# A change to a kernel

A Trainium2 kernel in raw Bass. Each change is traced through the code before it is run; then its result is given, and at the end why.

## The inputs

The reference program's inputs, by name, type and shape:

~~~text
x: float32 [32, 256, 256]
condB_t: float32 [32]
itok_B_34_63: int32 [32]
fside_Bx16xSxS_0: float32 [32, 16, 256, 256]
condB_dt: float32 [32]
condB_gatescore: float32 [32]
mask_Bx1xSxS_bk0: bool [32, 1, 256, 256]
L0_cond_W1: float32 [128, 512]
L0_cond_b1: float32 [512]
L0_cond_W2: float32 [512, 512]
L0_cond_b2: float32 [512]
L0_cond_Wsc: float32 [512, 256]
L0_cond_bsc: float32 [256]
L0_cond_Wsh: float32 [512, 256]
L0_cond_bsh: float32 [256]
L0_cond_gamma: float32 [256, 256]
L0_cond_beta: float32 [256, 256]
L0_cond_W_in: float32 [256, 256]
L0_cond_b_in: float32 [256]
L0_cond_W_out: float32 [256, 256]
L0_cond_b_out: float32 [256]
L1_cond_W_ada: float32 [256, 512]
L1_cond_b_ada: float32 [512]
L1_cond_Wq: float32 [256, 256]
L1_cond_bq: float32 [256]
L1_cond_Wk: float32 [256, 256]
L1_cond_bk: float32 [256]
L1_cond_Wv: float32 [256, 256]
L1_cond_bv: float32 [256]
L1_cond_Wo: float32 [256, 256]
L1_cond_bo: float32 [256]
L1_cond_W1: float32 [256, 1024]
L1_cond_b1: float32 [1024]
L1_cond_W2: float32 [1024, 256]
L1_cond_b2: float32 [256]
L1_cond_g2: float32 [256]
L1_cond_beta2: float32 [256]
L2_cond_A_grid: float32 [2, 256, 256]
L2_cond_B_grid: float32 [3, 256, 256]
L3_cond_Wq: float32 [256, 256]
L3_cond_bq: float32 [256]
L3_cond_Wk: float32 [256, 256]
L3_cond_bk: float32 [256]
L3_cond_Wv: float32 [256, 256]
L3_cond_bv: float32 [256]
L3_cond_Wo: float32 [256, 256]
L3_cond_bo: float32 [256]
L3_cond_W1: float32 [256, 1024]
L3_cond_b1: float32 [1024]
L3_cond_W2: float32 [1024, 256]
L3_cond_b2: float32 [256]
L3_cond_gamma1: float32 [256]
L3_cond_beta1: float32 [256]
L3_cond_gamma2: float32 [256]
L3_cond_beta2: float32 [256]
~~~

## The kernel

This version passes the check below. Parts that the changes do not touch are left out, as marked.

~~~python
import math
from collections import namedtuple
from contextlib import ExitStack
import numpy as np
import concourse.bass as bass
from concourse import mybir
F32 = mybir.dt.float32
F32R = mybir.dt.float32r
BF16 = mybir.dt.bfloat16
FP16 = mybir.dt.float16
U8 = mybir.dt.uint8
I32 = mybir.dt.int32
ALU = mybir.AluOpType
ACT = mybir.ActivationFunctionType
AX = mybir.AxisListType
# ... lines 16 to 26 left out
ROWS = {n: i for i, n in enumerate(("b_out", "bv1", "bo1", "b21", "bv3", "bo3", "b23"))}
SQUARE = {n: 8192 + 512 * i for i, n in enumerate(("W_in", "W_out", "o1", "o3", "q1", "k1", "v1", "q3", "k3", "v3"))}
PERIOD = 64
S3 = 160
def begin(layer, b):
# ... lines 32 to 38 stand in the diff
    "n1_tanh": -58, "n1_gate": -56, "win": -49, "win_out": -45,
# ... lines 40 to 121 stand in the diff
class Lane:
    def __init__(self, engine):
        self.op, self.passed = engine, {}
    def wait_ge(self, sem, value):
        if value > self.passed.get(sem.name, 0):
            self.passed[sem.name] = value
            self.op.wait_ge(sem, value)
def build(nc, A, OUT, scr, NB=32):
    starts = sorted((begin(layer, b) + 4 * n, layer, b, n) for b in range(NB) for layer in (1, 3) for n in range(8))
    units = [Unit(D, layer, b, n) for D, (_, layer, b, n) in enumerate(starts)]
    number = {(u.layer, u.b, u.n): u.D for u in units}
    due = {piece: {} for piece in P}
    for piece in P:
# ... lines 135 to 139 left out
    def at(t, piece):
        return due[piece].get(t, [])
    def unit_at(t, piece):
        return due[piece].get(t, [])
    def steps(t, piece, n, apart):
        return [(b, i) for i in range(n) for b in at(t - apart * i, piece)]
    with ExitStack() as ctx:
        def sb(name, shape, dt=F32):
            return ctx.enter_context(nc.sbuf_tensor(name, shape, dt))
        def sems(names):
            return [ctx.enter_context(nc.semaphore(n)) for n in names.split()]
        def units_of(name, n):
            return [sb(f"{name}{i}", [128, 512]) for i in range(n)]
        Wf = sb("Wf", [128, 4 * 2048 + len(SQUARE) * 512])
        ident = sb("ident", [128, 128])
# ... lines 155 to 161 left out
        caus = sb("caus", [128, 256])
        mh = sb("mh", [128, 2])
        hs, hb = sb("hs", [128, 2, 32]), sb("hb", [128, 2, 32])
        dtb, gtb = sb("dtb", [128, 32]), sb("gtb", [128, 32])
        MU = [sb(f"MU{i}", [128, 512], U8) for i in range(2)]
        MN = sb("MN", [128, 512], BF16)
        BT = [sb(f"BT{i}", [128, 1024]) for i in range(4)]
# ... lines 169 to 182 stand in the diff
        bF, bM, bT_ = bank[0:3]
        bS, bP, bV = bank[3:5], bank[5:7], bank[7]
        d_cols, d_t, d_it, d_wc0, d_wc1, d_wc2, d_wc3, d_bada, d_gb, d_win, d_wout, d_sq, d_rows, d_sc, d_scr = sems(
            "d_cols d_t d_it d_wc0 d_wc1 d_wc2 d_wc3 d_bada d_gb d_win d_wout d_sq d_rows d_sc d_scr")
        d_w1, d_w3, d_G, d_sten = sems("d_w1 d_w3 d_G d_sten")
        d_x, d_xn, d_ab = sems("d_x d_xn d_ab")
        d_m, d_bt, d_st, d_out = sems("d_m0 d_m1"), sems("d_bt0 d_bt1 d_bt2 d_bt3"), sems("d_st0 d_st1"), sems("d_out0 d_out1")
        g_const, g_zero, v_set, a_set, p_set, v_cf, v_mv = sems("g_const g_zero v_set a_set p_set v_cf v_mv")
        v_n1, p_n1, g_n1, a_n1, p_win, a_win = sems("v_n1 p_n1 g_n1 a_n1 p_win a_win")
        v_n2, p_n2, g_n2, a_n2, p_wout, g_xb = sems("v_n2 p_n2 g_n2 a_n2 p_wout g_xb")
# ... lines 193 to 201 stand in the diff
        p_c3, a_c3, p_o3, v_t, g_t, p_t4, a_t4, p_w3, a_w3, a_ge, p_w4, v_o = sems(
            "p_c3 a_c3 p_o3 v_t g_t p_t4 a_t4 p_w3 a_w3 a_ge p_w4 v_o")
# ... lines 204 to 206 left out
        def row2(name):
            a = ROWS[name] * 256
            return rows[:, a:a + 256].unsqueeze(1).broadcast_to([128, 2, 256])
        def v2(t):
            return t[:, :].rearrange("p (a n) -> p a n", a=2)
# ... lines 212 to 217 left out
        def half(t, i):
            return t[:, i * 256:i * 256 + 256]
# ... lines 220 to 225 left out
        CW = [*AA, *BB, QU[3], QH[3], KU[3]]
# ... lines 227 to 233 left out
        eh = z1[:, 320:384]
        adar, adab = z2[0:32, :], z3[0:32, :]
# ... lines 236 to 242 stand in the diff
        def width(layer, q):
            return 128 if layer == 3 and q == 0 else 256
        def front_bank(layer, b):
# ... lines 246 to 251 stand in the diff
            return bM if layer == 1 else bT_
        def stack_done(D):
            return 144 * (D // 4 + 1)
        def score_of(D, q):
            return 2 * D + q + 1
        def bias_of(D, q, h):
# ... lines 258 to 263 stand in the diff
            S.op.dma_start(cols[:, :], A["cols"]).then_inc(d_cols, 16)
            def conditioning(sem, a, z):
                for i in range(a, z):
                    S.op.dma_start(CW[i][:, :], A["wc"][:, i * 512:i * 512 + 512]).then_inc(sem, 16)
            def square(sem, first, last):
                a, z = SQUARE[first], SQUARE[last] + 512
                S.op.dma_start(Wf[:, a:z], A["wf"][:, a:z]).then_inc(sem, 16)
            conditioning(d_wc0, 0, 1)
            S.op.dma_start(ti, A["itok"].unsqueeze(0).broadcast_to([128, 32])).then_inc(d_it, 16)
            conditioning(d_wc1, 1, 5)
            S.op.dma_start(XT[:, :], A["xT"][0]).then_inc(d_x, 16)
# ... lines 275 to 281 left out
            S.op.dma_start(rows[:, :], A["rows"].unsqueeze(0).broadcast_to([128, len(ROWS) * 256])).then_inc(d_rows, 16)
            S.op.dma_start(X[0][:, :], A["x"][0]).then_inc(d_xn, 16)
            square(d_sq, "o1", "v3")
            S.op.dma_start(dtb[:, :], A["dt"].unsqueeze(0).broadcast_to([128, 32])).then_inc(d_sc, 16)
            S.op.dma_start(gtb[:, :], A["gate"].unsqueeze(0).broadcast_to([128, 32])).then_inc(d_sc, 16)
            q3 = lambda t: t.rearrange("p (a n) -> p a n", a=2)
            for t in ticks:
                for b in at(t, "scr"):
                    if b == 0:
                        S.wait_ge(v_set, 48)
                        S.op.dma_start(scr[:, :], adar).then_inc(d_scr, 16)
# ... lines 293 to 298 stand in the diff
                        S.wait_ge(v_o, 2 * (b - 5) + 2)
                        S.op.dma_start(X[b % 5][:, :], A["x"][b]).then_inc(d_xn, 16)
                for b in at(t, "ld_ab"):
                    S.wait_ge(d_scr, 16)
                    S.wait_ge(g_x1, 7 * (b - 1) + 6)
                    S.op.dma_start(AB[:, :], scr[b, :].unsqueeze(0).broadcast_to([128, 512])).then_inc(d_ab, 16)
                for b in at(t, "ld_mask"):
                    S.wait_ge(g_mn, b - 1)
# ... lines 307 to 313 left out
                for u in unit_at(t, "stack"):
                    if u.n % 2 == 0:
                        J, j, x = u.D // 2, u.n // 2, u.layer
# ... lines 317 to 351 left out
        def gpsimd():
            G = Lane(nc.gpsimd)
            G.op.memset(ident[:, :], 0.0).then_inc(g_const, 1)
            G.op.memset(caus[:, :], 0.0).then_inc(g_const, 1)
            G.wait_ge(g_const, 1)
            G.op.affine_select(out=ident[:, :], in_=ident[:, :], compare_op=ALU.not_equal, fill=1.0, base=0,
                               pattern=[[-1, 128]], channel_multiplier=1).then_inc(g_const, 1)
            G.wait_ge(g_const, 2)
            G.op.affine_select(out=caus[:, 128:256], in_=caus[:, 128:256], compare_op=ALU.is_ge, fill=NEG, base=0,
                               pattern=[[-1, 128]], channel_multiplier=1).then_inc(g_const, 1)
# ... lines 362 to 368 stand in the diff
                G.wait_ge(sem, n + 1)
# ... lines 370 to 377 left out
            def split_lo(t, x):
                for b in at(t, f"q{x}_lo"):
                    G.wait_ge(a_q[x], 3 * b + 3)
                    G.op.tensor_tensor(f32r(QU[x]), QU[x][:, :], QH[x][:, :], ALU.subtract).then_inc(g_q[x], 1)
# ... lines 382 to 400 stand in the diff
                    G.wait_ge(g_bt, 8 * b)
                    G.op.tensor_scalar(MN[:, :], MU[b % 2][:, :], NEG, None, ALU.mult).then_inc(g_mn, 1)
                for u in unit_at(t, "mask_add"):
                    if u.layer == 1:
                        k = 8 * u.b + u.n
                        G.wait_ge(d_bt[k % 4], 16 * (k // 4 + 1))
                        G.wait_ge(g_mn, u.b + 1)
                        G.op.tensor_tensor(v2(BT[k % 4]), v2(BT[k % 4]), MN[:, :].unsqueeze(1).broadcast_to([128, 2, 512]),
                                           ALU.add).then_inc(g_bt, 1)
# ... lines 410 to 472 left out
        def vector():
# ... lines 474 to 479 left out
            def wrap(e0, k, y, n):
                c1, c2 = 6.28125, 0.00193500518798828125
# ... lines 482 to 647 left out
            def attention(t):
                for q in range(2):
                    for u in unit_at(t, f"bias{q}"):
                        D, x, w = u.D, u.layer, width(u.layer, q)
                        V.wait_ge(p_score, score_of(D, q))
                        V.wait_ge(p_flip, head_of(D - 3, 1))
                        if x == 1:
                            k = 8 * u.b + u.n
                            V.wait_ge(g_bt, k + 1)
                        else:
                            V.wait_ge(g_const, 4)
                        for h in range(2):
# ... lines 660 to 663 left out
                                plus = caus[:, 128:256] if q == 0 else caus[:, :]
# ... lines 665 to 694 stand in the diff
                    all_stats(XT, sm1, v_n1, 10 * b)
# ... lines 696 to 698 left out
                for b in at(t, "n1_center"):
                    V.wait_ge(p_wout, b)
                    all_center(XT, sm1, v_n1)
# ... lines 702 to 739 left out
                    token_stats(x, smx, v_x1, 5 * b + 1)
# ... lines 741 to 748 stand in the diff
                    V.wait_ge(p_o1, b + 1)
# ... lines 750 to 767 left out
            def stencil(t):
                p, m, w1, low, r = *AA[0:4], bM
# ... lines 770 to 840 left out
        def scalar():
# ... lines 842 to 850 left out
            def attention(t):
                for q in range(2):
                    for u in unit_at(t, f"exp{q}"):
                        w = width(u.layer, q)
                        for h in range(2):
# ... lines 856 to 867 stand in the diff
            def token_norm(x, out, s, sem):
                for i in range(2):
                    S.op.activation(half(out, i), half(x, i), ACT.Identity, scale=s[:, i:i + 1],
                                    bias=s[:, 2 + i:3 + i]).then_inc(sem, 1)
            def to_cols(out, ps, sem, scale, bias):
# ... lines 873 to 879 stand in the diff
                        if b > 0:
                            for j in (4, 6):
                                D = number[x, b - 1, j]
                                S.wait_ge(d_st[D // 2 % 2], stack_done(D))
# ... lines 884 to 902 stand in the diff
                    S.wait_ge(v_n1, 10 * b + 9)
                    S.op.activation(bF[:, :], FU[:, :], ACT.Tanh).then_inc(a_n1, 1)
                for b in at(t, "win_out"):
                    S.wait_ge(v_set, 21)
                    S.wait_ge(p_win, b + 1)
                    to_cols(FY, bF, a_win, lambda m: 1.0, lambda m: col("b_in", m))
                for b in at(t, "n2_tanh"):
                    S.wait_ge(v_n2, 10 * b + 9)
                    S.op.activation(bF[:, :], FU[:, :], ACT.Tanh).then_inc(a_n2, 1)
                for b in at(t, "x1_norm"):
                    S.wait_ge(g_x1, 7 * b + 4)
# ... lines 914 to 920 stand in the diff
                    S.wait_ge(p_c1, b + 1)
                    S.op.activation(MC[:, :], bM[:, :], ACT.Copy).then_inc(a_c1, 1)
                for b in at(t, "m1_norm"):
                    S.wait_ge(g_m1, 5 * b + 4)
                    S.wait_ge(p_o1, b + 1)
# ... lines 926 to 931 stand in the diff
                    S.wait_ge(v_s, 17 * b)
                    to_cols(AA[g], wide_bank(1, b, g), a_w1, lambda m: 1.0, lambda m: col("bf1", 2 * g + m))
                for b in at(t, "w1_gelu"):
                    for g in range(4):
                        S.wait_ge(a_w1, 8 * b + 2 * g + 2)
                        S.op.activation(AA[g][:, :], AA[g][:, :], ACT.Gelu_apprx_sigmoid).then_inc(a_h1, 1)
                for b in at(t, "m3_norm"):
                    S.wait_ge(g_m3, 5 * b + 4)
                    S.wait_ge(d_out[b % 2], 16 * (b // 2))
# ... lines 941 to 957 stand in the diff
                    to_cols(BB[g], wide_bank(3, b, g), a_w3, lambda m: 1.0, lambda m: col("bf3", 2 * g + m))
                    if b == NB - 1:
                        gelu(b, g)
                for b in at(t, "w3_gelu"):
                    if b < NB - 1:
                        for g in range(4):
                            gelu(b, g)
        def tensor():
            T = Lane(nc.tensor)
            def small(ps, n_out, n_k, weight, rhs):
                for m in range(n_out):
                    for k in range(n_k):
                        last = T.op.matmul(ps[:, m * 32:m * 32 + 32], weight(k, m), rhs(k), start=(k == 0), stop=(k == n_k - 1))
# ... lines 971 to 990 left out
            def ada_rows():
                T.wait_ge(d_wc3, 32)
                T.wait_ge(v_set, 42)
                for k in range(2):
                    last = T.op.matmul(bP[0][0:32, :], hc[:, 8 + k, :], CW[9 + k][:, :], start=(k == 0), stop=(k == 1))
                last.then_inc(p_set, 1)
            def lin_T(ps, name, x):
                a = SQUARE[name]
                for m in range(2):
                    for k in range(2):
                        last = T.op.matmul(half(ps, m), Wf[:, a + k * 256 + m * 128:a + k * 256 + m * 128 + 128], half(x, k),
                                           start=(k == 0), stop=(k == 1))
                return last
            def lin_N(ps, name, x):
                a = SQUARE[name]
                for m in range(2):
                    for k in range(2):
                        last = T.op.matmul(half(ps, m), x[:, k * 256 + m * 128:k * 256 + m * 128 + 128],
                                           Wf[:, a + k * 256:a + k * 256 + 256], start=(k == 0), stop=(k == 1))
                return last
            def turn(ps, x):
                for d in range(2):
                    for s in range(2):
                        last = T.op.transpose(ps[:, d * 256 + s * 128:d * 256 + s * 128 + 128],
                                              x[:, s * 256 + d * 128:s * 256 + d * 128 + 128], ident[:, :])
                return last
            def widen(ps, x, w, g):
                for f in range(2):
                    for d in range(2):
                        c = w * 2048 + d * 1024 + (2 * g + f) * 128
                        last = T.op.matmul(half(ps, f), Wf[:, c:c + 128], half(x, d), start=(d == 0), stop=(d == 1))
                return last
            def narrow(ps, x, w, g):
                for f in range(2):
                    for q in range(2):
                        c = w * 2048 + (2 * g + f) * 256
                        last = T.op.matmul(half(ps, q), x[:, f * 256 + q * 128:f * 256 + q * 128 + 128], Wf[:, c:c + 256],
# ... lines 1028 to 1030 left out
            def attention(t):
                for q in range(2):
                    for u in unit_at(t, f"score{q}"):
                        D, et, w = u.D, u.n % 2, width(u.layer, q)
                        i = D // 2 % 2
                        k2 = Ks[i][0:96, et * 512:et * 512 + 512].rearrange("p (h k) -> p h k", h=2)
                        T.wait_ge(d_st[i], stack_done(D))
                        T.wait_ge(v_bias, bias_of(D - 1, q, 1))
                        T.op.matmul(bS[q][:, 0:2 * w].rearrange("p (h k) -> p h k", h=2),
                                    Qs[i][0:96, et * 256 + q * 128:et * 256 + q * 128 + 128], k2[:, :, 0:w],
                                    start=True, stop=True).then_inc(p_score, 1)
# ... lines 1042 to 1071 stand in the diff
                    T.wait_ge(d_sq, 16)
                    if x == 1:
# ... lines 1074 to 1076 left out
                    lin_T(front_bank(x, b), f"q{x}", H).then_inc(p_q[x], 1)
                for b in at(t, f"k{x}"):
                    T.wait_ge(a_q[x], 3 * b + 2)
                    lin_T(front_bank(x, b), f"k{x}", H).then_inc(p_k[x], 1)
# ... lines 1081 to 1087 left out
            for t in ticks:
# ... lines 1089 to 1111 left out
                for b in at(t, "wout"):
                    T.wait_ge(v_n2, 10 * b + 10)
                    T.wait_ge(d_wout, 16)
                    lin_N(bF, "W_out", FU).then_inc(p_wout, 1)
                    if b == 0:
                        warm(WARM["wout"])
                for b in at(t, "t1"):
                    T.wait_ge(g_x1, 7 * b + 6)
# ... lines 1120 to 1126 stand in the diff
                for b in at(t, "o1"):
                    T.wait_ge(a_c1, b + 1)
                    lin_N(bM, "o1", MC).then_inc(p_o1, 1)
                for b in at(t, "t2"):
                    T.wait_ge(a_m1, 2 * b + 2)
                    turn(bM, MC).then_inc(p_t2, 1)
# ... lines 1133 to 1145 left out
                for b in at(t, "s_mm"):
# ... lines 1147 to 1149 left out
                    for q, up, low in ((0, 1, 0), (1, 2, 3)):
                        for n, (k, w) in enumerate(((up, AA[1]), (low, AA[3]))):
                            last = T.op.matmul(half(bM, q), Gm[:, 128 * k:128 * k + 128], half(w, q), start=False,
                                               stop=(n == 1), skip_group_check=True)
                    last.then_inc(p_s, 1)
                for b in at(t, "t3"):
                    T.wait_ge(a_m3, 2 * b + 2)
                    T.wait_ge(v_o, 2 * (b - 2) + 2)
                    if b == NB - 1:
                        T.wait_ge(v_v[1], NB)
# ... lines 1160 to 1166 stand in the diff
                        T.wait_ge(v_v[3], NB - 1)
                        T.wait_ge(v_o, 2 * b)
                    else:
                        T.wait_ge(v_s, 17 * NB)
# ... lines 1171 to 1183 stand in the diff
                    if b < NB - 1:
                        T.wait_ge(a_w3, 8 * b + 2 * g)
                    else:
                        T.wait_ge(v_v[3], NB)
                        if g > 1:
                            T.wait_ge(a_w3, 8 * b + 2 * g - 2)
                    widen(wide_bank(3, b, g), TN, 2, g).then_inc(p_w3, 1)
# ... lines 1191 to 1223 left out
    G = np.zeros((256, 256), f)
# ... lines 1225 to 1257 left out
        "G": np.concatenate([_tiles(np.ascontiguousarray(G.T)), _tiles(np.ascontiguousarray(G2.T))], axis=1),
# ... lines 1259 to 1274 left out
~~~

## The check

Each version is built for the chip and then run in the instruction-level simulator with its race detector on. The run must end, and the outputs must be finite and agree with the reference within bounds. A version can fail by a data race, a semaphore race, a deadlock, NaN or inf, wrong values, a read of memory that it has not written, or a refusal by the build. The simulator fills memory that was never written with NaN and refuses most reads of bytes that still belong to an earlier tile.

## Change 1, to the kernel above

~~~diff
--- before.py
+++ after.py
@@ -32,7 +32,7 @@
     return PERIOD * b + (S3 if layer == 3 else 0)
 P = {
     "score0": -2, "score1": 0, "bias0": 1, "bias1": 3, "exp0": 3, "exp1": 6, "flip0": 7, "flip1": 7,
-    "high0": 8, "high1": 8, "low0": 10, "low1": 10, "pv0": 12, "pv1": 12, "pvn": 15,
+    "ev0": 8, "ev1": 10, "pv": 13, "cx": 14, "ct": 16, "pvn": 17,
     "ld_bt": -14, "mask_add": -9, "stack": -10,
     "ld_x": -103, "ld_xn": -34, "ld_ab": -34, "ld_mask": -109, "mask": -25,
     "n1_stats": -81, "n1_ones": -68, "n1_sum": -66, "n1_center": -65, "n1_rstd": -66, "n1_scale": -60,
@@ -40,82 +40,80 @@
     "n2_stats": -39, "n2_ones": -39, "n2_sum": -38, "n2_center": -36, "n2_rstd": -36, "n2_scale": -34,
     "n2_tanh": -31, "n2_gate": -31, "xb": -33, "wout": -30, "x1": -28, "x1_rstd": -25, "x1_norm": -25,
     "ada": -23, "t1": -21, "t1_out": -20, "x1_bo": -3, "q1": -19, "q1_out": -17, "q1_lo": -13,
-    "k1": -17, "k1_out": -13, "k1_lo": -10, "v1": -13, "v1_out": -9, "v1_hi": -5, "v1_sub": 7, "v1_mid": 8,
-    "v1_lo": 10,
-    "c1": 44, "c1_out": 45, "o1": 45, "m1": 47, "m1_rstd": 47, "m1_norm": 53, "m1_b": 71, "t2": 54, "t2_out": 54,
+    "k1": -17, "k1_out": -13, "k1_lo": -10, "v1": -13, "v1_out": -9,
+    "c1": 46, "c1_out": 46, "o1": 47, "m1": 49, "m1_rstd": 49, "m1_norm": 53, "m1_b": 71, "t2": 54, "t2_out": 54,
     "w1": 57, "w1_out": 58, "w1_gelu": 66, "w2": 68, "f1": 74,
     "s_pm": 74, "s_b": 82, "s_r": 74, "s_rp": 79, "s_re": 91, "s_ha": 83, "s_w": 91, "s_ab": 92, "s_row": 92,
     "s_mm": 95, "s_f": 104,
     "ld_w1": -24, "ld_sten": -46, "ld_w3": -277, "coefs": -21,
     "film_a": -72, "film": -62, "adas": -57, "scr": -48,
     "m3": -41, "m3_rstd": -41, "m3_norm": -35, "t3": -34, "t3_out": -33, "y3": -25, "q3": -30, "q3_out": -25,
-    "q3_lo": -24, "k3": -25, "k3_out": -24, "k3_lo": -14, "v3": -22, "v3_out": -19, "v3_hi": -4, "v3_sub": 1,
-    "v3_mid": 9, "v3_lo": 10, "c3": 45, "c3_out": 45, "o3": 46, "m4": 49, "m4_rstd": 50, "m4_norm": 52, "m4_b": 65,
+    "q3_lo": -24, "k3": -25, "k3_out": -24, "k3_lo": -14, "v3": -22, "v3_out": -19,
+    "c3": 46, "c3_out": 46, "o3": 47, "m4": 49, "m4_rstd": 50, "m4_norm": 52, "m4_b": 65,
     "t4": 53, "t4_out": 54, "w3": 55, "w3_out": 57, "w3_gelu": 67, "w4": 69, "out": 75, "st_out": 77,
 }
 LATE = {
     "m3", "m3_rstd", "m3_norm", "t3", "t3_out", "y3", "q3", "q3_out", "q3_lo", "k3", "k3_out", "k3_lo", "v3",
-    "v3_out", "v3_hi", "v3_sub", "v3_mid", "v3_lo", "c3", "c3_out", "o3", "m4", "m4_rstd", "m4_norm", "m4_b", "t4",
+    "v3_out", "c3", "c3_out", "o3", "m4", "m4_rstd", "m4_norm", "m4_b", "t4",
     "t4_out", "w3", "w3_out", "w3_gelu", "w4", "out", "st_out",
 }
 ATTENTION = {
-    "score0", "score1", "bias0", "bias1", "exp0", "exp1", "flip0", "flip1", "high0", "high1", "low0", "low1",
-    "pv0", "pv1", "pvn", "ld_bt", "mask_add", "stack",
+    "score0", "score1", "bias0", "bias1", "exp0", "exp1", "flip0", "flip1", "ev0", "ev1",
+    "pv", "cx", "ct", "pvn", "ld_bt", "mask_add", "stack",
 }
 OWN = {
     -2: {
         "score0_3": -22, "score1_3": -20, "bias0_3": -21, "bias1_3": -18, "exp0_3": -17, "exp1_3": -14,
-        "flip0_3": -13, "flip1_3": -13, "high0_3": -11, "high1_3": -11, "low0_3": -11, "low1_3": -11, "pv0_3": -6,
-        "pv1_3": -6, "pvn_3": -4, "stack_3": -37, "m3": -55, "m3_rstd": -48, "m3_norm": -45, "t3": -45, "t3_out": -43,
+        "flip0_3": -13, "flip1_3": -13, "ev0_3": -11, "ev1_3": -11,
+        "pv_3": -6, "cx_3": -5, "ct_3": -4, "pvn_3": -3, "stack_3": -37, "m3": -55, "m3_rstd": -48, "m3_norm": -45, "t3": -45, "t3_out": -43,
         "y3": -29, "q3": -41, "q3_out": -37, "q3_lo": -32, "k3": -37, "k3_out": -36, "k3_lo": -30, "v3": -29,
-        "v3_out": -22, "v3_hi": -22, "v3_sub": -21, "v3_mid": -16, "v3_lo": -14, "c3": 51, "c3_out": 112, "o3": 121,
+        "v3_out": -22, "c3": 51, "c3_out": 112, "o3": 121,
         "m4": 141, "m4_rstd": 145, "m4_norm": 150, "m4_b": 282, "t4": 153, "t4_out": 155, "w3": 159, "w3_out": 162,
         "w3_gelu": 393, "w4": 558, "out": 663, "st_out": 1000,
     },
     -1: {
         "score0_3": 96, "score1_3": 97, "bias0_3": 99, "bias1_3": 99, "exp0_3": 100, "exp1_3": 100, "flip0_3": 101,
-        "flip1_3": 101, "high0_3": 103, "high1_3": 103, "low0_3": 103, "low1_3": 103, "pv0_3": 106, "pv1_3": 106,
-        "pvn_3": 110, "stack_3": 611, "c1": 43, "c1_out": 46, "o1": 47, "m1": 50, "m1_rstd": 51, "m1_norm": 55,
+        "flip1_3": 101, "ev0_3": 103, "ev1_3": 103, "pv_3": 106, "cx_3": 108, "ct_3": 109, "pvn_3": 110, "stack_3": 611, "c1": 46, "c1_out": 47, "o1": 48, "m1": 50, "m1_rstd": 51, "m1_norm": 55,
         "m1_b": 82, "t2": 57, "t2_out": 60, "w1": 61, "w1_out": 65, "w1_gelu": 71, "w2": 77, "f1": 83, "s_pm": 83,
         "s_b": 91, "s_r": 85, "s_rp": 86, "s_ha": 93, "s_w": 93, "s_ab": 93, "s_row": 93, "s_f": 98, "m3": -54,
         "m3_rstd": -48, "m3_norm": 18, "t3": 32, "t3_out": 52, "y3": 229, "q3": 54, "q3_out": 54, "q3_lo": 59,
-        "k3": 57, "k3_out": 76, "k3_lo": 76, "v3": 77, "v3_out": 81, "v3_hi": 85, "v3_sub": 90, "v3_mid": 102,
-        "v3_lo": 239, "c3": 151, "c3_out": 160, "o3": 279, "m4": 440, "m4_rstd": 503, "m4_norm": 507, "m4_b": 638,
+        "k3": 57, "k3_out": 76, "k3_lo": 76, "v3": 77, "v3_out": 81,
+        "c3": 151, "c3_out": 160, "o3": 279, "m4": 440, "m4_rstd": 503, "m4_norm": 507, "m4_b": 638,
         "t4": 578, "t4_out": 635, "w3": 638, "w3_out": 742, "w3_gelu": 910, "w4": 653, "out": 885, "st_out": 1135,
     },
     0: {
         "score0_1": 5, "score1_1": 7, "bias0_1": 7, "bias1_1": 9, "exp0_1": 10, "exp1_1": 11, "flip0_1": 11,
-        "flip1_1": 11, "high0_1": 13, "high1_1": 14, "low0_1": 14, "low1_1": 14, "pv0_1": 15, "pv1_1": 16,
-        "pvn_1": 18, "ld_bt_1": -2, "mask_add_1": 7, "stack_1": 5, "ld_x": -343, "ld_xn": -75, "ld_ab": -31,
+        "flip1_1": 11, "ev0_1": 13, "ev1_1": 14, "pv_1": 16, "cx_1": 17, "ct_1": 18, "pvn_1": 19, "ld_bt_1": -2, "mask_add_1": 7, "stack_1": 5, "ld_x": -343, "ld_xn": -75, "ld_ab": -31,
         "ld_mask": -78, "mask": -37, "n1_stats": -306, "n1_ones": -206, "n1_sum": -175, "n1_center": -70,
         "n1_rstd": -63, "n1_scale": -61, "n1_gate": -52, "win": -47, "win_out": -39, "n2_sum": -39, "n2_center": -39,
         "n2_rstd": -39, "n2_scale": -39, "n2_tanh": -39, "n2_gate": -38, "xb": -67, "wout": -33, "x1": -33,
         "x1_rstd": -31, "x1_norm": -31, "ada": -27, "t1": -26, "t1_out": -26, "x1_bo": 26, "q1": -26, "q1_out": -26,
-        "q1_lo": -25, "k1": -26, "k1_out": -26, "k1_lo": -16, "v1": -25, "v1_out": -16, "v1_hi": -9, "v1_sub": 8,
-        "v1_mid": 12, "v1_lo": 15, "c1": 46, "c1_out": 46, "o1": 47, "m1": 51, "m1_rstd": 56, "m1_norm": 59,
+        "q1_lo": -25, "k1": -26, "k1_out": -26, "k1_lo": -16, "v1": -25, "v1_out": -16,
+        "c1": 48, "c1_out": 48, "o1": 49, "m1": 51, "m1_rstd": 56, "m1_norm": 59,
         "m1_b": 72, "t2": 59, "t2_out": 59, "w1": 59, "w1_out": 59, "w1_gelu": 69, "w2": 72, "f1": 80, "s_pm": 86,
         "s_b": 88, "s_r": 88, "s_rp": 90, "s_re": 95, "s_ha": 95, "s_w": 96, "s_ab": 97, "s_row": 98, "s_mm": 100,
         "s_f": 105, "m3": -52, "m3_rstd": -52, "m3_norm": -51, "t3": -51, "t3_out": -47, "y3": -31, "q3": -38,
-        "q3_out": -38, "q3_lo": -30, "k3": -37, "k3_out": -31, "k3_lo": -25, "v3": -30, "v3_out": -25, "v3_hi": -20,
-        "v3_sub": 0, "v3_mid": 4, "c3": 44, "m4": 47, "m4_rstd": 47, "t4": 54, "w3_gelu": 66, "out": 76, "st_out": 84,
+        "q3_out": -38, "q3_lo": -30, "k3": -37, "k3_out": -31, "k3_lo": -25, "v3": -30, "v3_out": -25,
+        "c3": 46, "t4": 54, "w3_gelu": 66, "out": 76, "st_out": 84,
     },
     1: {
-        "score0_1": 1, "score1_1": 3, "bias0_1": 3, "exp0_1": 6, "flip0_1": 11, "flip1_1": 11, "high0_1": 12,
-        "high1_1": 12, "low0_1": 14, "low0_3": 9, "low1_1": 14, "pv0_1": 15, "pv1_1": 15, "pvn_1": 18, "ld_bt_1": -16,
+        "score0_1": 1, "score1_1": 3, "bias0_1": 3, "exp0_1": 6, "flip0_1": 11, "flip1_1": 11, "ev0_1": 12,
+        "ev1_1": 14, "pv_1": 15, "cx_1": 16, "ct_1": 17, "pvn_1": 18, "ld_bt_1": -16,
         "mask_add_1": 1, "stack_1": -13, "stack_3": -9, "ld_x": -72, "ld_xn": -57, "ld_ab": -28, "ld_mask": -62,
         "mask": -16, "n1_ones": -80, "n1_sum": -78, "n1_rstd": -75, "n1_tanh": -56, "win": -55, "win_out": -53,
         "n2_stats": -51, "n2_ones": -50, "n2_sum": -47, "n2_center": -43, "n2_rstd": -43, "n2_scale": -38,
         "n2_tanh": -33, "n2_gate": -33, "xb": -29, "x1_rstd": -26, "x1_norm": -24, "ada": -21, "t1": -18,
         "t1_out": -18, "x1_bo": 5, "q1": -17, "q1_out": -16, "q1_lo": -10, "k1": -11, "k1_out": -11, "k1_lo": -3,
-        "v1": -10, "v1_hi": -4, "v1_sub": 0, "v1_mid": 0, "v1_lo": 15, "m1": 48, "m1_rstd": 49, "m1_norm": 52,
+        "v1": -10, "m1": 48, "m1_rstd": 49, "m1_norm": 52,
         "m1_b": 55, "t2": 56, "t2_out": 58, "w1": 59, "w1_out": 64, "w1_gelu": 70, "w2": 72, "f1": 78, "s_pm": 80,
         "s_r": 80, "s_rp": 88, "s_ha": 97, "s_w": 100, "s_ab": 101, "s_row": 106, "s_mm": 106, "s_f": 108,
-        "m3_rstd": -35, "y3": 0, "q3_lo": -25, "k3_out": -23, "k3_lo": -7, "v3_hi": -19, "v3_sub": -18, "v3_mid": -14,
-        "v3_lo": -10, "m4_b": 71, "out": 77,
+        "m3_rstd": -35, "y3": 0, "q3_lo": -25, "k3_out": -23, "k3_lo": -7,
+        "m4_b": 71, "out": 77,
     },
 }
+SPLIT = {}
 def place(piece, b, NB, layer=""):
-    return OWN.get(b - NB, OWN.get(b, {})).get(piece + layer, P[piece])
+    return OWN.get(b - NB, OWN.get(b, {})).get(piece + layer, SPLIT.get(piece + layer, P[piece]))
 WARM = {"start": 24, "c1": 12, "adas": 12, "win": 6, "n2_ones": 16, "wout": 24, "v1": 18, "flip": 4,
         "v3": 16, "o3": 14}
 Unit = namedtuple("Unit", "D layer b n")
@@ -169,14 +167,14 @@
         Qs = [sb(f"Qs{i}", [128, 512], F32R) for i in range(2)]
         Ks = [sb(f"Ks{i}", [128, 1024], F32R) for i in range(2)]
         PB = units_of("PB", 6)
-        PH = [sb(f"PH{i}", [128, 512], FP16) for i in range(4)]
-        PO = [sb(f"PO{i}", [128, 512], FP16) for i in range(4)]
-        VP = {x: sb(f"VP{x}", [128, 2 * 16 * 52], BF16) for x in (1, 3)}
+        PT = units_of("PT", 6)
+        VW = {x: sb(f"VW{x}", [128, 2 * 16 * 32]) for x in (1, 3)}
+        ET = [sb(f"ET{i}", [128, 256]) for i in range(2)]
         mx = {x: sb(f"mx{x}", [128, 32]) for x in (1, 3)}
-        rd = sb("rd", [128, 128])
-        XT, FU, FY, AB, H1, MC, MB, HB, TC, TN = (sb(n, [128, 512]) for n in (
-            "XT", "FU", "FY", "AB", "H1", "MC", "MB", "HB", "TC", "TN"))
+        rd = sb("rd", [128, 16])
+        XT, FU, AB, H1, HB, TN = (sb(n, [128, 512]) for n in ("XT", "FU", "AB", "H1", "HB", "TN"))
         X, Y3, AA, BB = units_of("X", 5), units_of("Y3", 2), units_of("AA", 4), units_of("BB", 4)
+        FY, MB, MC = XT, TN, AA[3]
         QU, QH, KU, KH, CX = ({x: sb(f"{n}{x}", [128, 512]) for x in (1, 3)} for n in ("QU", "QH", "KU", "KH", "CX"))
         sm1, sm2, smx, smm, sme, sm3, smt = (sb(n, [128, 16]) for n in ("sm1", "sm2", "smx", "smm", "sme", "sm3", "smt"))
         bank = [ctx.enter_context(nc.psum_tensor(f"bank{i}", [128, 512], F32)) for i in range(8)]
@@ -193,9 +191,9 @@
         v_x1, g_x1, a_x1, p_t1, a_t1, a_m1, a_m3, a_m4 = sems("v_x1 g_x1 a_x1 p_t1 a_t1 a_m1 a_m3 a_m4")
         p_q, a_q, g_q = ({x: sems(f"{n}{x}")[0] for x in (1, 3)} for n in ("p_q", "a_q", "g_q"))
         p_k, a_k, g_k = ({x: sems(f"{n}{x}")[0] for x in (1, 3)} for n in ("p_k", "a_k", "g_k"))
-        p_v, v_v, a_v, g_v = ({x: sems(f"{n}{x}")[0] for x in (1, 3)} for n in ("p_v", "v_v", "a_v", "g_v"))
-        g_mn, g_bt, p_score, v_bias, a_exp, p_flip, a_high, v_low, p_pv, v_pvn = sems(
-            "g_mn g_bt p_score v_bias a_exp p_flip a_high v_low p_pv v_pvn")
+        p_v, v_v = ({x: sems(f"{n}{x}")[0] for x in (1, 3)} for n in ("p_v", "v_v"))
+        g_mn, g_bt, p_score, v_bias, a_exp, p_flip, a_ev, v_ev, p_pv, a_cx, p_ct, v_pvn = sems(
+            "g_mn g_bt p_score v_bias a_exp p_flip a_ev v_ev p_pv a_cx p_ct v_pvn")
         p_c1, a_c1, p_o1, v_m1, g_m1, p_t2, a_t2, p_w1, a_w1, a_h1, p_w2, v_f1 = sems(
             "p_c1 a_c1 p_o1 v_m1 g_m1 p_t2 a_t2 p_w1 a_w1 a_h1 p_w2 v_f1")
         g_s, v_s, d_row, p_s, v_m3, g_m3, p_t3, a_t3 = sems("g_s v_s d_row p_s v_m3 g_m3 p_t3 a_t3")
@@ -236,7 +234,7 @@
         ang0 = [Y3[0][:, 32 * j:32 * j + 32] for j in range(3)]
         ang12 = [Y3[0][:, 96 + 64 * j:96 + 64 * j + 64] for j in range(3)]
         th1, th2 = Y3[0][:, 288:416], Y3[0][:, 416:480]
-        sA1, sB1, sB2, sCE = TC, TN, CX[3], Y3[1]
+        sA1, sB1, sB2, sCE = PT[5], TN, CX[3], Y3[1]
         pi2 = math.pi / 2
         def blocks(layer):
             return [(0, 0), (0, 1), (1, 1)] if layer == 3 else [(0, 0), (0, 1), (1, 0), (1, 1)]
@@ -246,6 +244,8 @@
             return bF if layer == 1 or b == NB - 1 else bT_
         def tail_bank(b):
             return bT_ if b < NB - 1 else bM
+        def turned(b):
+            return BB[3] if b < NB - 1 else AA[3]
         def wide_bank(layer, b, g):
             if b == NB - 1:
                 return ((bM, bF) if layer == 1 else (bF, bM))[g % 2]
@@ -258,6 +258,10 @@
             return 4 * D + 2 * q + h + 1
         def head_of(D, h):
             return 2 * D + h + 1
+        def flipped(D, h):
+            return PT[(2 * D + h) % 6]
+        def flipped_free(D):
+            return (D - 3) // 2 + 1
         def loads():
             S = Lane(nc.sync)
             S.op.dma_start(tv[:, 0, :], A["t"].unsqueeze(0).broadcast_to([128, 32])).then_inc(d_t, 16)
@@ -293,6 +297,7 @@
                 for b in at(t, "ld_x"):
                     if b > 0:
                         S.wait_ge(v_n1, 10 * (b - 1) + 6)
+                        S.wait_ge(v_n2, 10 * (b - 1) + 6)
                         S.op.dma_start(XT[:, :], A["xT"][b]).then_inc(d_x, 16)
                 for b in at(t, "ld_xn"):
                     if b > 0:
@@ -362,7 +367,7 @@
             for x in (*Ks, *Qs):
                 G.op.memset(f32(x), 0.0).then_inc(g_zero, 1)
             for x in (1, 3):
-                G.op.memset(VP[x][:, :], 1.0).then_inc(g_zero, 1)
+                G.op.memset(VW[x][:, :], 1.0).then_inc(g_zero, 1)
             G.wait_ge(v_set, 2)
             def rstd(v, out, sem, n):
                 G.op.tensor_scalar(out, v, -1.0, EPS, ALU.mult, ALU.add).then_inc(sem, 1)
@@ -382,19 +387,6 @@
                 for b in at(t, f"k{x}_lo"):
                     G.wait_ge(a_k[x], 3 * b + 3)
                     G.op.tensor_tensor(f32r(KU[x]), KU[x][:, :], KH[x][:, :], ALU.subtract).then_inc(g_k[x], 1)
-                H = H1 if x == 1 else HB
-                for b in at(t, f"v{x}_sub"):
-                    for s in range(2):
-                        vs = VP[x][:, s * 832:s * 832 + 832].rearrange("p (h c) -> p h c", c=52)
-                        us = half(H, s).rearrange("p (h d) -> p h d", d=16)
-                        G.wait_ge(a_v[x], 4 * b + s + 1)
-                        G.op.tensor_tensor(us, us, vs[:, :, 0:16], ALU.subtract).then_inc(g_v[x], 1)
-                for b in at(t, f"v{x}_lo"):
-                    for s in range(2):
-                        vs = VP[x][:, s * 832:s * 832 + 832].rearrange("p (h c) -> p h c", c=52)
-                        us = half(H, s).rearrange("p (h d) -> p h d", d=16)
-                        G.wait_ge(a_v[x], 4 * b + s + 3)
-                        G.op.tensor_tensor(vs[:, :, 32:48], us, vs[:, :, 16:32], ALU.subtract).then_inc(g_v[x], 1)
             for t in ticks:
                 for b in at(t, "mask"):
                     G.wait_ge(d_m[b % 2], 16 * (b // 2 + 1))
@@ -665,30 +657,24 @@
                             V.op.tensor_tensor_reduce(PB[(2 * D + q) % 6][:, h * 256:h * 256 + w], bS[q][:, h * w:h * w + w],
                                                       plus, -1.0, 3.0e38, ALU.add, ALU.min,
                                                       mx[x][:, c:c + 1]).then_inc(v_bias, 1)
-                for h in range(2):
-                    for u in unit_at(t, f"low{h}"):
-                        i, w = (2 * u.D + h) % 4, 128 * len(blocks(u.layer))
-                        V.wait_ge(a_high, head_of(u.D, h))
-                        V.wait_ge(p_pv, head_of(u.D - 2, h))
-                        V.op.tensor_tensor(PO[i][:, 0:w], bP[h][:, 0:w], PH[i][:, 0:w], ALU.subtract).then_inc(v_low, 1)
+                for u in unit_at(t, "ev1"):
+                    w = 128 * len(blocks(u.layer))
+                    V.wait_ge(p_flip, head_of(u.D, 1))
+                    V.wait_ge(p_pv, flipped_free(u.D))
+                    V.op.tensor_copy(flipped(u.D, 1)[:, 0:w], bP[1][:, 0:w]).then_inc(v_ev, 1)
                 for u in unit_at(t, "pvn"):
                     if u.n % 2 == 1:
                         J, j, x = u.D // 2, u.n // 2, u.layer
-                        pv = bV[:, :].rearrange("p (g c) -> p g c", c=64)
-                        V.wait_ge(p_pv, head_of(u.D, 1))
-                        V.wait_ge(v_pvn, 3 * J)
-                        V.op.reciprocal(pv[:, :, 49:50], pv[:, :, 48:49]).then_inc(v_pvn, 1)
-                        V.op.tensor_reduce(rd[:, :].rearrange("p (g d) -> p g d", d=16),
-                                           pv[:, :, 0:48].rearrange("p g (k d) -> p g d k", k=3), AX.X,
-                                           ALU.add).then_inc(v_pvn, 1)
-                        V.wait_ge(v_pvn, 3 * J + 2)
+                        pv = half(bV, J % 2).rearrange("p (a h c) -> p a h c", a=4, c=32)
+                        r = rd[:, 8 * (J % 2):8 * (J % 2) + 8].rearrange("p (a h) -> p a h", a=4)
+                        V.wait_ge(p_ct, J + 1)
+                        V.op.reciprocal(r, pv[:, :, :, 16]).then_inc(v_pvn, 1)
+                        V.wait_ge(v_pvn, 2 * J + 1)
                         V.wait_ge(p_c1 if x == 1 else p_c3, u.b)
                         V.op.tensor_tensor(
                             CX[x][:, :].rearrange("p (a c) -> p a c", a=4)[:, :, 32 * j:32 * j + 32]
                             .rearrange("p a (h d) -> p a h d", h=2),
-                            rd[:, :].rearrange("p (a h d) -> p a h d", a=4, h=2),
-                            pv[:, :, 49].rearrange("p (a h) -> p a h", a=4).unsqueeze(3).broadcast_to([128, 4, 2, 16]),
-                            ALU.mult).then_inc(v_pvn, 1)
+                            pv[:, :, :, 0:16], r.unsqueeze(3).broadcast_to([128, 4, 2, 16]), ALU.mult).then_inc(v_pvn, 1)
             def front(t):
                 for b in at(t, "n1_stats"):
                     V.wait_ge(d_x, 16 * (b + 1))
@@ -741,8 +727,13 @@
             def values(t, x):
                 for b in at(t, f"v{x}_out"):
                     V.wait_ge(p_v[x], b + 1)
-                    V.op.tensor_tensor(v2(H1 if x == 1 else HB), v2(front_bank(x, b)), row2(f"bv{x}"),
-                                       ALU.add).then_inc(v_v[x], 1)
+                    V.wait_ge(g_zero, 6)
+                    if b > 0:
+                        V.wait_ge(p_pv, number[x, b - 1, 7] // 2 + 1)
+                    V.op.tensor_tensor(
+                        VW[x][:, :].rearrange("p (k h c) -> p k h c", k=2, c=32)[:, :, :, 0:16],
+                        front_bank(x, b)[:, :].rearrange("p (k h d) -> p k h d", k=2, d=16),
+                        row2(f"bv{x}").rearrange("p k (h d) -> p k h d", d=16), ALU.add).then_inc(v_v[x], 1)
             def middle(t):
                 for b in at(t, "m1"):
                     x = X[b % 5]
@@ -856,12 +847,17 @@
                             c, o = 4 * u.n + 2 * q + h, PB[(2 * u.D + q) % 6][:, h * 256:h * 256 + w]
                             S.wait_ge(v_bias, bias_of(u.D, q, h))
                             S.op.activation(o, o, ACT.Exp, scale=-1.0, bias=mx[u.layer][:, c:c + 1]).then_inc(a_exp, 1)
-                for h in range(2):
-                    for u in unit_at(t, f"high{h}"):
-                        i, w = (2 * u.D + h) % 4, 128 * len(blocks(u.layer))
-                        S.wait_ge(p_flip, head_of(u.D, h))
-                        S.wait_ge(p_pv, head_of(u.D - 2, h))
-                        S.op.activation(PH[i][:, 0:w], bP[h][:, 0:w], ACT.Copy).then_inc(a_high, 1)
+                for u in unit_at(t, "ev0"):
+                    w = 128 * len(blocks(u.layer))
+                    S.wait_ge(p_flip, head_of(u.D, 0))
+                    S.wait_ge(p_pv, flipped_free(u.D))
+                    S.op.activation(flipped(u.D, 0)[:, 0:w], bP[0][:, 0:w], ACT.Copy).then_inc(a_ev, 1)
+                for u in unit_at(t, "cx"):
+                    if u.n % 2 == 1:
+                        J = u.D // 2
+                        S.wait_ge(p_pv, J + 1)
+                        S.wait_ge(p_ct, J - 1)
+                        S.op.activation(ET[J % 2][:, :], half(bV, J % 2), ACT.Copy).then_inc(a_cx, 1)
             def gelu(b, g):
                 S.wait_ge(a_w3, 8 * b + 2 * g + 2)
                 S.op.activation(BB[g][:, :], BB[g][:, :], ACT.Gelu).then_inc(a_ge, 1)
@@ -873,7 +869,6 @@
                 for m in range(2):
                     S.op.activation(half(out, m), half(ps, m), ACT.Identity, scale=scale(m), bias=bias(m)).then_inc(sem, 1)
             def project(t, x):
-                H = H1 if x == 1 else HB
                 for n, U, hi, p, a, s in (("q", QU[x], QH[x], p_q[x], a_q[x], 0.25), ("k", KU[x], KH[x], p_k[x], a_k[x], 1.0)):
                     for b in at(t, f"{n}{x}_out"):
                         S.wait_ge(p, b + 1)
@@ -884,19 +879,6 @@
                         to_cols(U, front_bank(x, b), a, lambda m: s, lambda m: col(f"b{n}{x}", m))
                         S.wait_ge(a, 3 * b + 2)
                         S.op.activation(f32r(hi), U[:, :], ACT.Copy).then_inc(a, 1)
-                for b in at(t, f"v{x}_hi"):
-                    S.wait_ge(v_v[x], b + 1)
-                    S.wait_ge(g_zero, 6)
-                    if b > 0:
-                        S.wait_ge(p_pv, head_of(number[x, b - 1, 7], 1))
-                    for s in range(2):
-                        vs = VP[x][:, s * 832:s * 832 + 832].rearrange("p (h c) -> p h c", c=52)
-                        S.op.activation(vs[:, :, 0:16], half(H, s).rearrange("p (h d) -> p h d", d=16), ACT.Copy).then_inc(a_v[x], 1)
-                for b in at(t, f"v{x}_mid"):
-                    for s in range(2):
-                        vs = VP[x][:, s * 832:s * 832 + 832].rearrange("p (h c) -> p h c", c=52)
-                        S.wait_ge(g_v[x], 4 * b + s + 1)
-                        S.op.activation(vs[:, :, 16:32], half(H, s).rearrange("p (h d) -> p h d", d=16), ACT.Copy).then_inc(a_v[x], 1)
             for t in ticks:
                 attention(t)
                 for b in at(t, "n1_tanh"):
@@ -914,7 +896,7 @@
                     token_norm(X[b % 5], X[b % 5], smx, a_x1)
                 for b in at(t, "t1_out"):
                     S.wait_ge(p_t1, b + 1)
-                    S.wait_ge(g_v[1], 4 * b)
+                    S.wait_ge(p_v[1], b)
                     S.op.activation(H1[:, :], bF[:, :], ACT.Copy).then_inc(a_t1, 1)
                 project(t, 1)
                 for b in at(t, "c1_out"):
@@ -926,6 +908,7 @@
                     token_norm(X[b % 5], MC, smm, a_m1)
                 for b in at(t, "t2_out"):
                     S.wait_ge(p_t2, b + 1)
+                    S.wait_ge(p_w3, 4 * (b - 2))
                     to_cols(MB, bM, a_t2, lambda m: col("g2", m), lambda m: col("beta2", m))
                 for b, g in steps(t, "w1_out", 4, 2):
                     S.wait_ge(p_w1, 4 * b + g + 1)
@@ -941,17 +924,20 @@
                     token_norm(X[b % 5], Y3[b % 2], sm3, a_m3)
                 for b in at(t, "t3_out"):
                     S.wait_ge(p_t3, b + 1)
-                    S.wait_ge(g_v[3], 4 * b)
+                    S.wait_ge(p_v[3], b)
                     to_cols(HB, front_bank(3, b), a_t3, lambda m: col("ga1", m), lambda m: col("be1", m))
                 project(t, 3)
                 for b in at(t, "c3_out"):
                     S.wait_ge(p_c3, b + 1)
-                    S.op.activation(TC[:, :], tail_bank(b)[:, :], ACT.Copy).then_inc(a_c3, 1)
+                    if b < NB - 1:
+                        S.wait_ge(p_w4, 4 * b)
+                    S.op.activation(turned(b)[:, :], tail_bank(b)[:, :], ACT.Copy).then_inc(a_c3, 1)
                 for b in at(t, "m4_norm"):
                     S.wait_ge(g_t, 6 * b + 4)
-                    token_norm(Y3[b % 2], TC, smt, a_m4)
+                    token_norm(Y3[b % 2], turned(b), smt, a_m4)
                 for b in at(t, "t4_out"):
                     S.wait_ge(p_t4, b + 1)
+                    S.wait_ge(p_w1, 4 * min(b + 3, NB))
                     to_cols(TN, tail_bank(b), a_t4, lambda m: col("ga2", m), lambda m: col("be2", m))
                 for b, g in steps(t, "w3_out", 4, 2):
                     S.wait_ge(p_w3, 4 * b + g + 1)
@@ -1042,30 +1028,37 @@
                 for h in range(2):
                     for u in unit_at(t, f"flip{h}"):
                         T.wait_ge(a_exp, bias_of(u.D, 1, h))
-                        T.wait_ge(v_low, head_of(u.D - 1, h))
+                        T.wait_ge(v_ev if h else a_ev, u.D)
                         for c, (k, q) in enumerate(blocks(u.layer)):
                             last = T.op.transpose(bP[h][:, c * 128:c * 128 + 128],
                                                   PB[(2 * u.D + q) % 6][:, h * 256 + k * 128:h * 256 + k * 128 + 128], ident[:, :])
                         last.then_inc(p_flip, 1)
                         if u.layer == 1 and u.b == 0:
                             warm(WARM["flip"])
-                for h in range(2):
-                    for u in unit_at(t, f"pv{h}"):
-                        D, x, j, et = u.D, u.layer, u.n // 2, u.n % 2
-                        head, i = 8 * et + 2 * j + h, (2 * D + h) % 4
-                        T.wait_ge(g_v[x], 4 * u.b + 4)
-                        T.wait_ge(v_low, head_of(D, h))
-                        if et == 0:
-                            T.wait_ge(v_pvn, 3 * (D // 2 - 1) + 3)
+                for u in unit_at(t, "pv"):
+                    if u.n % 2 == 1:
+                        J, x, j = u.D // 2, u.layer, u.n // 2
+                        T.wait_ge(v_v[x], u.b + 1)
+                        T.wait_ge(a_ev, u.D + 1)
+                        T.wait_ge(v_ev, u.D + 1)
+                        T.wait_ge(v_pvn, 2 * (J - 2) + 2)
+                        for k in range(2):
+                            q = 128 if k == 1 and x == 3 else 0
+                            for s in range(4):
+                                et, h = s // 2, s % 2
+                                v = (k * 16 + 8 * et + 2 * j + h) * 32
+                                last = T.op.matmul(half(bV, J % 2)[32 * s:32 * s + 32, q:256], VW[x][:, v:v + 32],
+                                                   flipped(u.D - 1 + et, h)[:, k * 256:k * 256 + 256 - q],
+                                                   start=(k == 0), stop=(k == 1), tile_position=(0, 32 * s))
+                        last.then_inc(p_pv, 1)
+                for u in unit_at(t, "ct"):
+                    if u.n % 2 == 1:
+                        J = u.D // 2
+                        T.wait_ge(a_cx, J + 1)
                         for q in range(2):
-                            ks = [(c, k) for c, (k, qq) in enumerate(blocks(x)) if qq == q]
-                            o = (q * 4 + et * 2 + h) * 64
-                            for n, (c, k) in enumerate(ks):
-                                vv = VP[x][:, (k * 16 + head) * 52:(k * 16 + head) * 52 + 49]
-                                T.op.matmul(bV[:, o:o + 49], PH[i][:, c * 128:c * 128 + 128], vv, start=(n == 0), stop=False)
-                                last = T.op.matmul(bV[:, o:o + 49], PO[i][:, c * 128:c * 128 + 128], vv, start=False,
-                                                   stop=(n == len(ks) - 1))
-                        last.then_inc(p_pv, 1)
+                            last = T.op.transpose(half(bV, J % 2)[:, q * 128:q * 128 + 128], ET[J % 2][:, q * 128:q * 128 + 128],
+                                                  ident[:, :])
+                        last.then_inc(p_ct, 1)
             def project(t, x):
                 H = H1 if x == 1 else HB
                 for b in at(t, f"q{x}"):
@@ -1120,7 +1113,7 @@
                     turn(bF, X[b % 5]).then_inc(p_t1, 1)
                 project(t, 1)
                 for b in at(t, "c1"):
-                    T.wait_ge(v_pvn, 3 * (number[1, b, 7] // 2) + 3)
+                    T.wait_ge(v_pvn, 2 * (number[1, b, 7] // 2) + 2)
                     if b > 0:
                         T.wait_ge(v_s, 17 * (b - 1) + 17)
                     turn(bM, CX[1]).then_inc(p_c1, 1)
@@ -1160,7 +1153,7 @@
                     turn(front_bank(3, b), Y3[b % 2]).then_inc(p_t3, 1)
                 project(t, 3)
                 for b in at(t, "c3"):
-                    T.wait_ge(v_pvn, 3 * (number[3, b, 7] // 2) + 3)
+                    T.wait_ge(v_pvn, 2 * (number[3, b, 7] // 2) + 2)
                     if b < NB - 2:
                         T.wait_ge(v_v[3], b + 2)
                     elif b == NB - 2:
@@ -1171,13 +1164,13 @@
                     turn(tail_bank(b), CX[3]).then_inc(p_c3, 1)
                 for b in at(t, "o3"):
                     T.wait_ge(a_c3, b + 1)
-                    lin_N(tail_bank(b), "o3", TC).then_inc(p_o3, 1)
+                    lin_N(tail_bank(b), "o3", turned(b)).then_inc(p_o3, 1)
                     if b == NB - 1:
                         T.wait_ge(v_v[3], NB)
                         warm(WARM["o3"], bF)
                 for b in at(t, "t4"):
                     T.wait_ge(a_m4, 2 * b + 2)
-                    turn(tail_bank(b), TC).then_inc(p_t4, 1)
+                    turn(tail_bank(b), turned(b)).then_inc(p_t4, 1)
                 for b, g in steps(t, "w3", 4, 2):
                     T.wait_ge(d_w3, 16)
                     T.wait_ge(a_t4, 2 * b + 2)
~~~

### Trace

1. Hunks in order.
 - Schedule tables: `high/low/pv0/pv1` become `ev0, ev1, pv, cx, ct`; the value-splitting pieces vanish.
 - Buffers: PH, PO, VP become PT (6), VW (2), ET (2), small rd. FY, MB, MC become XT, TN, AA[3]; sA1 becomes PT[5]; TC becomes `turned(b)`.
 - Semaphores: a_v, g_v, a_high, v_low go; a_ev, v_ev, a_cx, p_ct come.
 - `ld_x` gains a v_n2 wait; the GpSimd memset moves to VW and its split loops go.
 - Vector: ev1, pvn, v_out. Scalar: ev0, cx, waits in t1_out, t2_out, t3_out, c3_out, t4_out. Tensor: flip, pv, ct, c1, c3, o3, t4.

2. Space. Removed bytes per partition: PH 4096, PO 4096, VP 6656, rd 512, four units 8192, together 23552. Added: PT 12288, VW 8192, ET 2048, rd 64, together 22592. The kernel shrinks.

3. Is FY = XT safe? `win_out` writes XT after p_win b+1, which follows FU, which follows the centred XT. The next `ld_x` waits `v_n1 >= 10*(b-1)+6` and `v_n2 >= 10*(b-1)+6`, the centre counts. `ld_x` stands at 64b-103 and n2_center of b-1 at 64b-100, so the sync queue blocks about three ticks. Stacks lead scores by 8 and ld_bt leads mask_add by 5, so no cycle forms. The all_center body is left out; its p_wout wait fits a write to bF.

4. Is MC = AA[3] safe? The stencil's `low` is AA[3]. c1 waits `v_s >= 17*(b-1)+17`, the whole stencil of b-1, and c1_out waits p_c1. w1_out g=3 follows p_w1, a_t2, p_t2, the last MC read. Closed. `turned(b)` = BB[3] is guarded by `p_w4 >= 4*b`; for b=31 it is AA[3], and c3 there waits `v_s >= 17*NB`. The m4_norm overwrite follows g_t, which follows o3.

5. Is MB = TN safe? t2_out(b) waits `p_w3 >= 4*(b-2)`, batches through b-3. t4_out(b') waits `p_w1 >= 4*min(b'+3, NB)`, batches through b'+2. The writers therefore alternate t2_out(b'+2), t4_out(b'), t2_out(b'+3). Ticks for b'=0: w1 of b=2 ends near 191, t4_out at 214, w3 at 215 to 221, t2_out(3) at 246. For b'=29: w1(31) from 2045, t4_out 2070. No deadlock and no overlap.

6. Values. `g_zero >= 6` matches 2 Ks + 2 Qs + 2 VW. v_out fills columns 0:16 of each 32, leaving ones in 16:32. Reuse waits `p_pv >= number[x,b-1,7]//2+1`, exactly that pair's count. Layer 1 steady: pv at 64b-23, v_out at 64b-9. H1 and HB are now only read by projections, so `p_v[x] >= b` covers their reuse, PE matmuls completing in order.

7. PT slots: `(2*D+h) % 6` reuses the slot of D-3, and `flipped_free(D)` = (D-3)//2+1 counts its pair. D=4 waits p_pv 1, D=5 waits 2; pv of pair 1 is at tick 25 against ev0 of D=5 at 28. For b=30, 6 against 9; for b=31, 118 against 123. No cycle. D=2 gives 0, no wait.

8. pv arithmetic. lhsT is VW [128,32], rhs N=256, output partitions 32s:32s+32. Layer 1 blocks are c=2k+q, hence k*256. Layer 3 has (1,1) at c=2, columns 256:384, N=128, output 128:256. The Trainium skill page on PSUM says the start flag clears one bank by the quadrants written; s selects distinct quadrants, so k=1 accumulates on its own k=0. The earlier half is already final. The tile start of 32s matches the output partition.

9. cx copies 256 columns, ct transposes each 128 block into [query, (et h c)]. `pv` as (a h c) gives a = (q, et), and column 16 is the ones sum. CX column et*128+32j+16h+d is head 8et+2j+h. ET[J%2] reuse waits `p_ct >= J-1`, the count including J-2. rd halves are covered by the earlier wait of 2J-1. The tensor_tensor has one PSUM input.

10. bV is now double-buffered by halves of one bank, and pv(J) waits only `v_pvn >= 2*(J-2)+2`. Can PE write while Vector reads pvn(J-1)? Normally pvn(J-1) is at 17 and ev1 of J's odd unit at 8+10=18 on the FIFO Vector queue, so v_ev carries the order. Batches 0 and 1 give 19 and 18 against 22; b=31 layer 3 gives 110 against 111.

11. For b=30 layer 3, ev1 is -11 and pvn is -3: with s the odd start of J-1, both fall at s-3, and `attention` issues ev1 first. For n=1 to n=3, score0 of n=7 at s+2 waits on bias0 at s-1 and restores the order. For n=3 to n=5, no printed tensor wait does. The halves are disjoint bytes, so this is only a bank-level exposure. The PSUM page of the Trainium skill says bank and quadrant, not address, decides a collision. In time, ct(J-1) is at s-4 with pvn behind it, and pv(J) is at s+2, six ticks later, so actual overlap is unlikely.

12. Tail: c1 waits 2*(number//2)+2, two increments per pair, correct; pvn of n=7 at 45 precedes c1 at 46. sA1 = PT[5] is first overwritten at D=2, long after setup.

13. Counts, shapes, aliases and slots agree. The riskiest access is the shared bV bank, closed at byte level by the J-2 wait and mostly by v_ev for the bank. The tie in batch 30 leaves a possible but not certain conflict. The forecast is a pass, with a bank conflict as the chief alternative.

Verdict before the run: it passes the check (chance of passing: 66 in 100).

### Result

The version failed with a data race.

~~~text
PsumBankConflict: PSUM bank conflict (core 0): DVE READ(bank7) and the earlier PE WRITE(bank7) both use PSUM bank 7, partitions 0-31, and nothing orders them: the earlier instruction is PE instruction #11437 and engine DVE is only synchronized with PE instructions through #11426.
Prior Instruction I-42040 :  PE Matmult wait:S[v_pvn]>=498 out=[dt.float32@bank7_set:[[512, 32], [1, 256]]] in=[dt.float32@PT4_set:[[512, 128], [1, 256]], dt.float32@VW3_set+128:[[1024, 128], [1, 32]]] start_tensor_calc=True stop_tensor_calc=False tile_size=(128, 32) tile_position=(0, 0) 
Current Instruction I-16273 : DVE Reciprocal wait:S[p_ct]>=250 out=[dt.float32@rd_set+8:[[16, 128], [1, 8]]] in=[dt.float32@bank7_set+272:[[512, 128], [32, 8]]]  update:S[v_pvn]++1
~~~

## Trying a fix

Step 11 found it. The prior Matmult's `v_pvn>=498` is J=250 (batch 30, layer 3, n=5), writing half 0; the current Reciprocal's `p_ct>=250` is J=249 (n=3), reading half 1 at offset 272. Both use bank7, partitions 0-31, so `pv` must wait for all of the previous `pvn`.

~~~diff
--- before.py
+++ after.py
@@ -1042,5 +1042,5 @@
                         T.wait_ge(a_ev, u.D + 1)
                         T.wait_ge(v_ev, u.D + 1)
-                        T.wait_ge(v_pvn, 2 * (J - 2) + 2)
+                        T.wait_ge(v_pvn, 2 * (J - 1) + 2)
                         for k in range(2):
                             q = 128 if k == 1 and x == 3 else 0
~~~

The count 2*J covers both increments of `pvn(J-1)`, so `pv(J)` and the `cx(J)` behind it follow its last bank read; `ct(J)` and `pvn(J)` were already chained. No space is added. Deadlock is unlikely: `pvn(J-1)` stands four ticks before `pv(J)` normally, five in batch 30 and four in batch 31. A second fault among the reused buffers, partly guarded by left-out lines, is the main risk. Chance of passing: 86 in 100.

The patched version passed the check.

The run confirms that `2 * (J - 1) + 2` closes the reported race and that no deadlock or further fault stops the check; the patched version was not run on a chip. It is a cure, adding only order that the shared bank needs. It takes away overlap between `pv(J)` and `pvn(J-1)`, which the shared bank does not allow; the halves and the rest of the change stay. Placing `pvn` ahead of `ev1` in the batch 30 row might also order the reported pair, through `v_ev`; that was not tried.

## Why change 1 failed

The deciding rule, in the message and on the Trainium skill's PSUM page, is that ordering goes by bank and quadrant, not address. That page measured a TensorE write overlapping a VectorE read as `PSUM_COLLISION`, with mostly wrong read data. A chip would be harmed whenever the two overlap. Before the change, the even unit's `pv` waited for `3 * (D // 2 - 1) + 3`, every `v_pvn` increment of the previous pair.

The trace in hindsight. Step 11 reached the exact place: batch 30, "For n=3 to n=5, no printed tensor wait does". It then called this "only a bank-level exposure" and relied on "six ticks later, so actual overlap is unlikely". Ticks fix the order within each engine's program, not time across engines, and the check asks for an ordering. Step 13 then turned an unordered pair into "possible but not certain", although a PSUM bank conflict that nothing orders is reported as a data race. Three printed facts show the gap before any run: the wait `v_pvn, 2 * (J - 2) + 2` leaves out `pvn(J-1)`, both halves live in `bV`, and in batch 30 `ev1` is issued before `pvn`, so `v_ev` does not carry the order. The same tie of `ev1` and `pvn` holds from n=5 to n=7, a pair that step 11 did not list.

Step 7 has a slip that does not matter. It used the default table for D=5, but batch 0 of layer 1 has `"pv_1": 16` and `"ev0_1": 13`. The ticks are 28 and 33, not 25 and 28, and the order still holds.

To carry over. When a change double-buffers two halves of one PSUM bank, require an order between any two accesses by different engines to the same quadrant of that bank, whichever half each one uses. Check this in the default schedule and in every special row. A gap in schedule ticks between two engines is not an ordering.
